# A change to a kernel

A Trainium2 kernel in Tile for eight cores. Each change is traced through the code before it is run; then its result is given, and at the end why.

## The inputs

From the reference program:

~~~python
kernel_name = 'mk_seq_postln_d1_jaxref_r4_c9b5e2'
~~~

The reference program's inputs, by name, type and shape, before any split over the cores:

~~~text
L0_attn_x: bfloat16 [8, 2048, 256]
L0_attn_Wq: bfloat16 [256, 256]
L0_attn_bq: bfloat16 [256]
L0_attn_Wk: bfloat16 [256, 256]
L0_attn_bk: bfloat16 [256]
L0_attn_Wv: bfloat16 [256, 256]
L0_attn_bv: bfloat16 [256]
L0_attn_Wo: bfloat16 [256, 256]
L0_attn_bo: bfloat16 [256]
L0_attn_rw: bfloat16 [16, 16, 64]
L0_ffn_Wg: bfloat16 [256, 1024]
L0_ffn_bg: bfloat16 [1024]
L0_ffn_Wu: bfloat16 [256, 1024]
L0_ffn_bu: bfloat16 [1024]
L0_ffn_Wd: bfloat16 [1024, 256]
L0_ffn_bd: bfloat16 [256]
L0_ffn_Wq: bfloat16 [256, 512]
L0_ffn_keys: bfloat16 [4, 64, 2, 64]
L0_ffn_down_embed: bfloat16 [1024, 256]
L0_ffn_up_embed: bfloat16 [1024, 256]
~~~

## The kernel

This version passes the check below. Lines that stand in the diff are not repeated here, as marked.

~~~python
import concourse.bass as bass
import concourse.tile as tile
from concourse import mybir
from concourse.masks import make_identity
F32 = mybir.dt.float32
BF16 = mybir.dt.bfloat16
I32 = mybir.dt.int32
ALU = mybir.AluOpType
ACTF = mybir.ActivationFunctionType
AX = mybir.AxisListType
def input_shard_spec():
    return {"L0_attn_x": (("core_a", "core_b", "hbm"), None, None)}
def kernel(tc: tile.TileContext, ins: dict, outs: list) -> None:
    nc = tc.nc
    out = outs[0][:]
    x_in = ins["L0_attn_x"][:]
    A = lambda n: ins["L0_attn_" + n][:]
    Fi = lambda n: ins["L0_ffn_" + n][:]
    V, S, P, T = nc.vector, nc.scalar, nc.gpsimd, nc.tensor
    EPS = 1e-6
    LNEPS = 1e-5
    from contextlib import ExitStack
    with ExitStack() as st:
        pool = lambda name, bufs: st.enter_context(tc.sbuf_pool(name=name, bufs=bufs))
        psum = lambda name, bufs: st.enter_context(tc.psum_pool(name=name, bufs=bufs))
        cp = pool("const", 1)
        p2 = pool("p2", 2)
        pa_st = ExitStack()
        pa = pa_st.enter_context(tc.sbuf_pool(name="pa", bufs=1))
        pa3 = pa_st.enter_context(tc.sbuf_pool(name="pa3", bufs=3))
        ps_mm = psum("ps_mm", 3)
        ps_y = psum("ps_y", 2)
# ... lines 33 to 38 stand in the diff
        wk = cp.tile([128, 2, 256], BF16, name="wk")
        wv = cp.tile([128, 2, 256], BF16, name="wv")
        wq = cp.tile([128, 2, 256], BF16, name="wq")
        wo = cp.tile([128, 2, 256], BF16, name="wo")
        rwl = pa.tile([128, 2, 64], BF16, name="rwl")
        brow = cp.tile([128, 2, 256], BF16, name="brow")
# ... lines 45 to 51 stand in the diff
        keys = pa.tile([128, 2, 128], BF16, name="keys")
        ident = cp.tile([128, 128], BF16, name="ident")
        make_identity(nc, ident[:])
        bvb = pa.tile([128, 256], BF16, name="bvb")
        V.memset(brow[:], 0.0)
        w2 = lambda a: a.rearrange("(c p) e -> p c e", p=128)
        vec = lambda a: a.rearrange("(c p) -> c p", p=128)
        ld = nc.sync.dma_start
        ld2 = nc.scalar.dma_start
        ld(out=x_sb[:, 0:4, :], in_=xv[:, 0:4, :])
        ld2(out=wk[:], in_=w2(A("Wk")))
        ld(out=bcol_in[18:20, :], in_=vec(A("bk")))
        ld2(out=bcol_in[16:18, :], in_=vec(A("bq")))
        ld(out=x_sb[:, 4:8, :], in_=xv[:, 4:8, :])
        ld2(out=rwl[:], in_=A("rw").rearrange("(c h) e f -> (h e) c f", c=2))
        ld(out=wv[:], in_=w2(A("Wv")))
        ld2(out=bcol_in[0:8, :], in_=vec(Fi("bg")))
        ld2(out=bcol_in[8:16, :], in_=vec(Fi("bu")))
        ld(out=x_sb[:, 8:12, :], in_=xv[:, 8:12, :])
        ld(out=wq[:], in_=w2(A("Wq")))
        ld(out=x_sb[:, 12:16, :], in_=xv[:, 12:16, :])
        ld(out=bvb[:], in_=A("bv").partition_broadcast(128))
        ld(out=wo[:], in_=w2(A("Wo")))
        ld(out=brow[0:1, 0, :], in_=A("bo").unsqueeze(0))
        ld(out=brow[0:1, 1, :], in_=Fi("bd").unsqueeze(0))
        ld(out=keys[:], in_=w2(Fi("keys").rearrange("h k p n -> (h k) (p n)")))
        for dc in range(2):
            src = Fi("Wq")[dc * 128:(dc + 1) * 128, :].rearrange("d (p h n) -> d p h n", p=2, h=4)
            for pp in range(2):
                ld(out=wfq[:, dc, :, pp, :], in_=src[:, pp])
        ld(out=de[:], in_=w2(Fi("down_embed")))
        ld(out=wg[:], in_=w2(Fi("Wg")))
        ld(out=wu[:], in_=w2(Fi("Wu")))
        ld(out=wd[:], in_=w2(Fi("Wd")))
        ld(out=ue[:], in_=w2(Fi("up_embed")))
        hm_i = cp.tile([128, 8], I32, name="hm_i")
        P.iota(hm_i[:], [[-16, 8]], base=0, channel_multiplier=1)
        hm1 = cp.tile([128, 8], BF16, name="hm1")
        hm = cp.tile([128, 8], BF16, name="hm")
        V.tensor_scalar(out=hm1[:], in0=hm_i[:], scalar1=0.0, scalar2=None, op0=ALU.is_ge)
        V.scalar_tensor_tensor(out=hm[:], in0=hm_i[:], scalar=15.0, in1=hm1[:], op0=ALU.is_le, op1=ALU.mult)
        rwb = cp.tile([128, 2, 8, 64], BF16, name="rwb")
        for c in range(2):
            V.tensor_tensor(out=rwb[:, c], in0=rwl[:, c].unsqueeze(1).to_broadcast([128, 8, 64]),
                            in1=hm[:].unsqueeze(2).to_broadcast([128, 8, 64]), op=ALU.mult)
        rwf = rwb[:].rearrange("p c h f -> p c (h f)")
        ones0 = cp.tile([128, 128], BF16, name="ones0")
        P.memset(ones0[:], 0.0)
        P.memset(ones0[0:1, :], 1.0)
        epsc = cp.tile([128, 128], BF16, name="epsc")
        P.memset(epsc[:], EPS)
        kvm = cp.tile([128, 8, 34], BF16, name="kvm")
        P.memset(kvm[:], 0.0)
        P.memset(kvm[0:64, :, 0:16], 1.0)
        P.memset(kvm[0:64, :, 32:33], 1.0)
        P.memset(kvm[64:128, :, 16:32], 1.0)
        P.memset(kvm[64:128, :, 33:34], 1.0)
        kio = cp.tile([128, 512], I32, name="kio")
        P.iota(kio[:], [[0, 8], [1, 64]], base=0, channel_multiplier=0)
        iotaJ = cp.tile([128, 128, 2], BF16, name="iotaJ")
        P.iota(iotaJ[:], [[1, 128], [0, 2]], base=0, channel_multiplier=0, allow_small_or_imprecise_dtypes=True)
        mhalf = cp.tile([128, 4], F32, name="mhalf")
        P.memset(mhalf[:], -0.5)
        iota8 = cp.tile([128, 8, 32], BF16, name="iota8")
        P.iota(iota8[:], [[1, 8], [0, 32]], base=0, channel_multiplier=0, allow_small_or_imprecise_dtypes=True)
        tokm = cp.tile([128, 4, 32], BF16, name="tokm")
# ... lines 118 to 244 stand in the diff
            V.bn_aggr(out=mv[:], in_=bst[:])
            rs = p3.tile([128, 1], F32, name="rs")
            P.tensor_scalar(out=mv[:, 1:2], in0=mv[:, 1:2], scalar1=LNEPS, scalar2=None, op0=ALU.add)
# ... lines 248 to 443 stand in the diff
~~~

## The check

Each version is built for the chip and then run in the instruction-level simulator with its race detector on. The run must end, and the outputs must be finite and agree with the reference within bounds. A version can fail by a data race, a semaphore race, a deadlock, NaN or inf, wrong values, a read of memory that it has not written, or a refusal by the build. The simulator fills memory that was never written with NaN and refuses most reads of bytes that still belong to an earlier tile. Tile gives a tile its slot at its first write; tiles of one tag take their slots in the order in which the code first writes them, while other ready work may be reordered; a deadlock over slots is found when the kernel is built.

## Change 1, to the kernel above

~~~diff
--- before.py
+++ after.py
@@ -33,6 +33,7 @@
         ps_sm = psum("ps_sm", 2)
         ps_g = psum("ps_g", 1)
         MM = lambda: ps_mm.tile([128, 512], F32, name="mm", tag="mm")
+        SM = lambda shape, dt, name: ps_sm.tile(shape, dt, name=name, tag="sm")
         YY = lambda: ps_y.tile([128, 512], F32, name="yy", tag="yy")
         x_sb = pa.tile([128, 16, 256], BF16, name="x_sb")
         xv = x_in[0].rearrange("(p t) d -> p t d", t=16)
@@ -45,7 +46,7 @@
         bcol_in = pa.tile([32, 128], BF16, name="bcol_in")
         wg = cp.tile([128, 2, 1024], BF16, name="wg")
         wu = cp.tile([128, 2, 1024], BF16, name="wu")
-        de = pa.tile([128, 8, 256], BF16, name="de")
+        de = cp.tile([128, 8, 256], BF16, name="de")
         ue = cp.tile([128, 8, 256], BF16, name="ue")
         wd = cp.tile([128, 8, 256], BF16, name="wd")
         wfq = pa.tile([128, 2, 4, 2, 64], BF16, name="wfq")
@@ -118,127 +119,138 @@
         P.memset(tokm[:], 0.0)
         for q in range(4):
             P.memset(tokm[32 * q:32 * q + 32, q, :], 1.0)
-        bct = ps_sm.tile([128, 32], BF16, name="bct", tag="sm")
-        T.transpose(bct[:, 0:20], bcol_in[0:20, :], ident[0:20, 0:20])
-        bcol = cp.tile([128, 20], F32, name="bcol")
-        V.tensor_copy(out=bcol[:], in_=bct[:, 0:20])
         BG = lambda c: bcol[:, c:c + 1]
         BU = lambda c: bcol[:, 8 + c:9 + c]
         BQ = lambda m: bcol[:, 16 + m:17 + m]
         BK = lambda m: bcol[:, 18 + m:19 + m]
-        onec = cp.tile([128, 1], BF16, name="onec")
-        P.memset(onec[:], 1.0)
         xT = cp.tile([128, 2, 2048], BF16, name="xT")
         vext = pa.tile([128, 16, 8, 34], BF16, name="vext")
         P.memset(vext[:, :, :, 32:34], 1.0)
-        kvx = ps_g.tile([128, 276], F32, name="kvx", tag="g")
-        kv = kvx[:, 0:272].rearrange("p (a b) -> p a b", b=34)
-        xs = kvx[:, 272:274]
-        def make_q(b):
+        bcol = cp.tile([128, 20], F32, name="bcol")
+        kvm2 = cp.tile([128, 8, 32], BF16, name="kvm2")
+        kvx = ps_g.tile([128, 8, 34], F32, name="kvx", tag="g")
+        deT = cp.tile([128, 2, 1024], BF16, name="deT")
+        keyT = cp.tile([128, 2, 128], BF16, name="keyT")
+        wfqT = cp.tile([128, 4, 256], BF16, name="wfqT")
+        wsim = cp.tile([128, 2, 512], BF16, name="wsim")
+        kvb = cp.tile([128, 8, 34], BF16, name="kvb")
+        dp = st.enter_context(tc.tile_pool(name="land", bufs=1, space=bass.MemoryType.DRAM))
+        every = [dp.tile([8, 128, 1024], BF16, name="every%d" % b) for b in range(3)]
+        lastland = [cp.tile([128, 8, 256], BF16, name="ll%d" % t) for t in range(4)]
+        ET = mybir.EngineType
+        qTs, qps = {}, {}
+        def q_chunks(b):
             bs = slice(b * 512, b * 512 + 512)
-            qT = p2.tile([128, 2, 512], BF16, name="qT")
-            for m in range(2):
+            def qT_piece(m):
+                if m == 0:
+                    qTs[b] = p2.tile([128, 2, 512], BF16, name="qT")
+                    qps[b] = p2.tile([128, 8, 512], BF16, name="qp")
                 pp = MM()
                 for dc in range(2):
                     T.matmul(pp[:], wq[:, dc, m * 128:m * 128 + 128], xT[:, dc, bs], start=dc == 0, stop=dc == 1)
-                S.activation(out=qT[:, m, :], in_=pp[:], func=ACTF.Identity, bias=BQ(m), scale=1.0)
-            qp = p2.tile([128, 8, 512], BF16, name="qp")
-            for pr in range(8):
+                S.activation(out=qTs[b][:, m, :], in_=pp[:], func=ACTF.Identity, bias=BQ(m), scale=1.0)
+            def qp_piece(pr):
                 m, r = pr // 4, pr % 4
                 pp = MM()
-                T.matmul(pp[:], rwf[:, m, r * 128:r * 128 + 128], qT[:, m, :], start=True, stop=True)
-                if b == 0 and r % 2:
-                    V.tensor_scalar(out=qp[:, pr, :], in0=pp[:], scalar1=0.0, scalar2=None, op0=ALU.max)
-                else:
-                    S.activation(out=qp[:, pr, :], in_=pp[:], func=ACTF.Relu)
-            return qp
-        for b in range(4):
+                T.matmul(pp[:], rwf[:, m, r * 128:r * 128 + 128], qTs[b][:, m, :], start=True, stop=True)
+                S.activation(out=qps[b][:, pr, :], in_=pp[:], func=ACTF.Relu)
+            return [lambda m=m: qT_piece(m) for m in range(2)] + [lambda p=p: qp_piece(p) for p in range(8)]
+        def x_transpose(b):
             bs = slice(b * 512, b * 512 + 512)
-            tp = ps_sm.tile([128, 2, 512], BF16, name="tp", tag="sm")
+            tp = SM([128, 2, 512], BF16, "tp")
             for t in range(4):
                 for dc in range(2):
                     T.transpose(tp[:, dc, t * 128:t * 128 + 128], x_sb[:, 4 * b + t, dc * 128:dc * 128 + 128], ident[:])
-            V.tensor_copy(out=xT[:, :, bs], in_=tp[:])
-            kT = pa3.tile([128, 2, 512], BF16, name="kT")
+            S.copy(out=xT[:, :, bs], in_=tp[:])
+        kTs = {}
+        def k_proj(b, m):
+            bs = slice(b * 512, b * 512 + 512)
+            if m == 0:
+                kTs[b] = pa.tile([128, 2, 512], BF16, name="kT%d" % (b % 2))
+            pp = YY()
+            for dc in range(2):
+                T.matmul(pp[:], wk[:, dc, m * 128:m * 128 + 128], xT[:, dc, bs], start=dc == 0, stop=dc == 1)
+            S.activation(out=kTs[b][:, m, :], in_=pp[:], func=ACTF.Identity, bias=BK(m), scale=1.0)
+        def v_pair(tt0):
+            vp = YY()
+            for u in range(2):
+                for dc in range(2):
+                    T.matmul(vp[:, u * 256:u * 256 + 256], xT[:, dc, (tt0 + u) * 128:(tt0 + u) * 128 + 128], wv[:, dc, :],
+                             start=dc == 0, stop=dc == 1)
+            S.activation(out=vext[:, tt0:tt0 + 2, :, 0:32].rearrange("p t a b -> p (t a) b"),
+                         in_=vp[:].rearrange("p (a b) -> p a b", b=32), func=ACTF.Copy)
+        kpts = {}
+        def k_feat(tt):
+            b, t = tt // 4, tt % 4
+            kpts[tt] = pa3.tile([128, 2, 4, 128], BF16, name="kpt")
             for m in range(2):
-                kp_ = YY()
+                pp = MM()
+                T.matmul(pp[:], kTs[b][:, m, t * 128:t * 128 + 128], rwf[:, m, :], start=True, stop=True)
+                V.tensor_scalar(out=kpts[tt][:, m].rearrange("p r f -> p (r f)"), in0=pp[:], scalar1=0.0, scalar2=EPS,
+                                op0=ALU.max, op1=ALU.add)
+        def kv_acc(tt):
+            for pr in range(8):
+                T.matmul(kvx[:, pr, :], kpts[tt][:, pr // 4, pr % 4, :], vext[:, tt, pr, :],
+                         start=(tt == 0 and pr == 0), stop=tt == 15, skip_group_check=True)
+        with tc.manual_schedule(engines={ET.PE, ET.Activation, ET.DVE}):
+            x_transpose(0)
+            bct = SM([128, 32], BF16, "bct")
+            T.transpose(bct[:, 0:20], bcol_in[0:20, :], ident[0:20, 0:20])
+            V.tensor_copy(out=bcol[:], in_=bct[:, 0:20])
+            k_proj(0, 0)
+            k_proj(0, 1)
+            q0 = q_chunks(0)
+            for tt in range(16):
+                b = tt // 4
+                if tt % 2 == 0:
+                    v_pair(tt)
+                if b < 3:
+                    if tt % 4 == 1:
+                        x_transpose(b + 1)
+                    elif tt % 4 == 2:
+                        k_proj(b + 1, 0)
+                    elif tt % 4 == 3:
+                        k_proj(b + 1, 1)
+                else:
+                    for _ in range(2):
+                        q0.pop(0)()
+                k_feat(tt)
+                if tt >= 2:
+                    kv_acc(tt - 2)
+            V.tensor_tensor(out=kvm2[:], in0=bvb[:].rearrange("p (a b) -> p a b", b=32), in1=kvm[:, :, 0:32], op=ALU.mult)
+            kv_acc(14)
+            q0.pop(0)()
+            kv_acc(15)
+            q0.pop(0)()
+            t1 = pa.tile([128, 8, 32], F32, name="t1")
+            V.tensor_tensor(out=t1[:], in0=kvm2[:], in1=kvx[:, :, 32:33].to_broadcast([128, 8, 32]), op=ALU.mult)
+            kvf = pa.tile([128, 8, 34], F32, name="kvf")
+            V.tensor_tensor(out=kvf[:], in0=kvx[:], in1=kvm[:], op=ALU.mult)
+            V.tensor_tensor(out=kvb[:, :, 0:32], in0=kvf[:, :, 0:32], in1=t1[:], op=ALU.add)
+            V.tensor_copy(out=kvb[:, :, 32:34], in_=kvf[:, :, 32:34])
+            tp = SM([128, 2, 128], BF16, "tp3")
+            for c in range(2):
+                T.transpose(tp[:, c, :], keys[:, c, :], ident[:])
+            S.copy(out=keyT[:], in_=tp[:])
+            tp = SM([128, 4, 256], BF16, "tp4")
+            for h in range(4):
                 for dc in range(2):
-                    T.matmul(kp_[:], wk[:, dc, m * 128:m * 128 + 128], xT[:, dc, bs], start=dc == 0, stop=dc == 1)
-                S.activation(out=kT[:, m, :], in_=kp_[:], func=ACTF.Identity, bias=BK(m), scale=1.0)
-            for t2 in range(2):
-                vp = YY()
-                for u in range(2):
-                    tt = 4 * b + 2 * t2 + u
-                    for dc in range(2):
-                        T.matmul(vp[:, u * 256:u * 256 + 256], xT[:, dc, tt * 128:tt * 128 + 128], wv[:, dc, :],
-                                 start=dc == 0, stop=dc == 1)
-                tt0 = 4 * b + 2 * t2
-                S.activation(out=vext[:, tt0:tt0 + 2, :, 0:32].rearrange("p t a b -> p (t a) b"),
-                             in_=vp[:].rearrange("p (a b) -> p a b", b=32), func=ACTF.Copy)
-                for u in range(2):
-                    tt = tt0 + u
-                    kpt = pa3.tile([128, 2, 4, 128], BF16, name="kpt")
-                    for m in range(2):
-                        pp = MM()
-                        tk = (2 * t2 + u) * 128
-                        T.matmul(pp[:], kT[:, m, tk:tk + 128], rwf[:, m, :], start=True, stop=True)
-                        o = kpt[:, m].rearrange("p r f -> p (r f)")
-                        if m == 0 or tt % 8 == 0:
-                            V.tensor_scalar(out=o, in0=pp[:], scalar1=0.0, scalar2=None, op0=ALU.max)
-                        else:
-                            S.activation(out=o, in_=pp[:], func=ACTF.Relu)
-                    for pr in range(8):
-                        T.matmul(kv[:, pr, :], kpt[:, pr // 4, pr % 4, :], vext[:, tt, pr, :],
-                                 start=(tt == 0 and pr == 0), stop=False, skip_group_check=True)
-                    for dc in range(2):
-                        T.matmul(xs[:, dc:dc + 1], x_sb[:, tt, dc * 128:dc * 128 + 128], onec[:],
-                                 start=False, stop=(tt == 15), skip_group_check=True)
-        qp0 = make_q(0)
-        xse = pa.tile([128, 2, 128], BF16, name="xse")
-        V.tensor_scalar(out=xse[:], in0=xs.unsqueeze(2).to_broadcast([128, 2, 128]), scalar1=EPS, scalar2=None, op0=ALU.mult)
-        for dc in range(2):
-            T.matmul(kv[:, :, 0:32], xse[:, dc, :], wv[:, dc, :], start=False, stop=dc == 1, skip_group_check=True)
-        ksm = pa.tile([128, 8], F32, name="ksm")
-        V.tensor_scalar(out=ksm[:], in0=kv[:, :, 32], scalar1=EPS * 2048, scalar2=None, op0=ALU.add)
-        t1 = pa.tile([128, 8, 32], F32, name="t1")
-        V.tensor_tensor(out=t1[:], in0=bvb[:].rearrange("p (a b) -> p a b", b=32),
-                        in1=ksm[:].unsqueeze(2).to_broadcast([128, 8, 32]), op=ALU.mult)
-        kvf = pa.tile([128, 8, 34], F32, name="kvf")
-        V.tensor_tensor(out=kvf[:, :, 0:32], in0=kv[:, :, 0:32], in1=t1[:], op=ALU.add)
-        V.tensor_copy(out=kvf[:, :, 32:34], in_=ksm[:].unsqueeze(2).to_broadcast([128, 8, 2]))
-        kvb = cp.tile([128, 8, 34], BF16, name="kvb")
-        V.tensor_tensor(out=kvb[:], in0=kvf[:], in1=kvm[:], op=ALU.mult)
-        deT = cp.tile([128, 2, 1024], BF16, name="deT")
-        for dc in range(2):
-            tp = ps_sm.tile([128, 8, 128], BF16, name="tp2", tag="sm")
-            for c in range(8):
-                T.transpose(tp[:, c, :], de[:, c, dc * 128:dc * 128 + 128], ident[:])
-            V.tensor_copy(out=deT[:, dc, :], in_=tp[:].rearrange("p a b -> p (a b)"))
-        keyT = cp.tile([128, 2, 128], BF16, name="keyT")
-        tp = ps_sm.tile([128, 2, 128], BF16, name="tp3", tag="sm")
-        for c in range(2):
-            T.transpose(tp[:, c, :], keys[:, c, :], ident[:])
-        V.tensor_copy(out=keyT[:], in_=tp[:])
-        wfqT = pa.tile([128, 4, 256], BF16, name="wfqT")
-        tp = ps_sm.tile([128, 4, 256], BF16, name="tp4", tag="sm")
-        for h in range(4):
-            for dc in range(2):
-                T.transpose(tp[:, h, dc * 128:dc * 128 + 128], wfq[:, dc, h].rearrange("d p n -> d (p n)"), ident[:])
-        V.tensor_copy(out=wfqT[:], in_=tp[:])
-        wsim = cp.tile([128, 2, 512], BF16, name="wsim")
-        for dc in range(2):
-            for pp in range(2):
-                wp = MM()
-                for h in range(4):
-                    T.matmul(wp[:, h * 64:h * 64 + 64], wfqT[pp * 64:pp * 64 + 64, h, dc * 128:dc * 128 + 128],
-                             keyT[pp * 64:pp * 64 + 64, h // 2, (h % 2) * 64:(h % 2) * 64 + 64], start=True, stop=True)
-                S.copy(out=wsim[:, dc, pp * 256:pp * 256 + 256], in_=wp[:, 0:256])
-        dp = st.enter_context(tc.tile_pool(name="land", bufs=1, space=bass.MemoryType.DRAM))
-        every = [dp.tile([8, 128, 1024], BF16, name="every%d" % b) for b in range(3)]
-        lastland = [cp.tile([128, 8, 256], BF16, name="ll%d" % t) for t in range(4)]
+                    T.transpose(tp[:, h, dc * 128:dc * 128 + 128], wfq[:, dc, h].rearrange("d p n -> d (p n)"), ident[:])
+            S.copy(out=wfqT[:], in_=tp[:])
+        def wsim_part(dc, pp):
+            wp = MM()
+            for h in range(4):
+                T.matmul(wp[:, h * 64:h * 64 + 64], wfqT[pp * 64:pp * 64 + 64, h, dc * 128:dc * 128 + 128],
+                         keyT[pp * 64:pp * 64 + 64, h // 2, (h % 2) * 64:(h % 2) * 64 + 64], start=True, stop=True)
+            S.copy(out=wsim[:, dc, pp * 256:pp * 256 + 256], in_=wp[:, 0:256])
+        def deT_part(dc, half):
+            tp = ps_mm.tile([128, 4, 128], BF16, name="tp2", tag="mm")
+            for c in range(4):
+                T.transpose(tp[:, c, :], de[:, half * 4 + c, dc * 128:dc * 128 + 128], ident[:])
+            S.copy(out=deT[:, dc, half * 512:half * 512 + 512], in_=tp[:].rearrange("p a b -> p (a b)"))
         pa_st.close()
         p3 = st.enter_context(tc.sbuf_pool(name="p3", bufs=3, reuse_waits="tile"))
-        def ln_tile(yp, dst):
+        def ln_stats(yp):
             bst = p3.tile([128, 6], F32, name="bst")
             V.bn_stats(out=bst[:], in_=yp)
             mv = p3.tile([128, 2], F32, name="mv")
@@ -248,196 +260,286 @@
             P.tensor_tensor(out=rs[:], in0=mv[:, 1:2], in1=mhalf[:, 0:1], op=ALU.pow)
             nm = p3.tile([128, 1], F32, name="nm")
             P.tensor_scalar(out=nm[:], in0=mv[:, 0:1], scalar1=rs[:], scalar2=-1.0, op0=ALU.mult, op1=ALU.mult)
-            S.activation(out=dst, in_=yp, func=ACTF.Identity, scale=rs[:], bias=nm[:])
-        def stage1(b, qp):
-            ob = p2.tile([128, 4, 256], BF16, name="obf")
-            for t in range(4):
-                at = ps_sm.tile([128, 8, 34], F32, name="at", tag="sm")
-                T.matmul(at[:], epsc[:], kvb[:], start=True, stop=False, skip_group_check=True)
-                for pr in range(8):
-                    T.matmul(at[:, pr, :], qp[:, pr, t * 128:t * 128 + 128], kvb[:, pr, :], start=False, stop=pr == 7,
-                             skip_group_check=True)
-                nr = p3.tile([128, 8, 2], F32, name="nr")
-                V.tensor_scalar(out=nr[:], in0=at[:, :, 32:34], scalar1=EPS, scalar2=None, op0=ALU.add)
-                rn = p3.tile([128, 8, 2], F32, name="rn")
-                V.reciprocal(out=rn[:], in_=nr[:])
-                V.tensor_tensor(out=ob[:, t, :].rearrange("p (a h d) -> p a h d", a=8, h=2),
-                                in0=at[:, :, 0:32].rearrange("p a (h d) -> p a h d", h=2),
-                                in1=rn[:].unsqueeze(3).to_broadcast([128, 8, 2, 16]), op=ALU.mult)
-            oT = p2.tile([128, 2, 512], BF16, name="oT")
-            x1 = p2.tile([128, 4, 256], BF16, name="x1")
-            x1T = p2.tile([128, 2, 512], BF16, name="x1T")
-            for t in range(4):
-                ts = slice(t * 128, t * 128 + 128)
-                gs = slice(b * 512 + t * 128, b * 512 + t * 128 + 128)
-                tp = ps_sm.tile([128, 2, 128], BF16, name="tpo", tag="sm")
-                for dc in range(2):
-                    T.transpose(tp[:, dc, :], ob[:, t, dc * 128:dc * 128 + 128], ident[:])
-                S.copy(out=oT[:, :, ts], in_=tp[:])
-                yp = YY()
-                yp = yp[:, 0:256]
-                for dc in range(2):
-                    T.matmul(yp, oT[:, dc, ts], wo[:, dc, :], start=dc == 0, stop=False)
-                T.matmul(yp, ones0[:], brow[:, 0, :], start=False, stop=False)
-                for dc in range(2):
-                    T.matmul(yp[:, dc * 128:dc * 128 + 128], xT[:, dc, gs], ident[:], start=False, stop=dc == 1)
-                ln_tile(yp, x1[:, t, :])
-                tp = ps_sm.tile([128, 2, 128], BF16, name="tpo", tag="sm")
-                for dc in range(2):
-                    T.transpose(tp[:, dc, :], x1[:, t, dc * 128:dc * 128 + 128], ident[:])
-                S.copy(out=x1T[:, :, ts], in_=tp[:])
-            return x1T
-        def topk(b, x1T):
-            tv = p2.tile([128, 2, 16, 8], F32, name="tv")
-            for t in range(4):
-                sp = ps_sm.tile([128, 512], F32, name="sim", tag="sm")
-                for dc in range(2):
-                    T.matmul(sp[:], x1T[:, dc, t * 128:t * 128 + 128], wsim[:, dc, :], start=dc == 0, stop=dc == 1)
-                pk = p3.tile([128, 512], I32, name="pk")
-                V.scalar_tensor_tensor(out=pk[:], in0=sp[:].bitcast(I32), scalar=-64, in1=kio[:],
-                                       op0=ALU.bitwise_and, op1=ALU.bitwise_or)
-                pkf = pk[:].bitcast(F32)
-                for pp in range(2):
-                    for h in range(4):
-                        V.max(out=tv[:, pp, t * 4 + h, :], in_=pkf[:, (pp * 4 + h) * 64:(pp * 4 + h) * 64 + 64])
+            return rs, nm
+        class Blk:
+            pass
+        blk = [Blk() for _ in range(4)]
+        def A1(b, t):
+            B = blk[b]
+            if t == 0:
+                B.ob = p2.tile([128, 4, 256], BF16, name="obf")
+                B.oT = p2.tile([128, 2, 512], BF16, name="oT")
+                B.x1 = p2.tile([128, 4, 256], BF16, name="x1")
+                B.x1T = p2.tile([128, 2, 512], BF16, name="x1T")
+                B.tv = p2.tile([128, 2, 16, 8], F32, name="tv")
+                B.yp, B.ln = {}, {}
+            qp = qps[b]
+            at = SM([128, 8, 34], F32, "at")
+            T.matmul(at[:], epsc[:], kvb[:], start=True, stop=False, skip_group_check=True)
+            for pr in range(8):
+                T.matmul(at[:, pr, :], qp[:, pr, t * 128:t * 128 + 128], kvb[:, pr, :], start=False, stop=pr == 7,
+                         skip_group_check=True)
+            nr = p3.tile([128, 8, 2], F32, name="nr")
+            V.tensor_scalar(out=nr[:], in0=at[:, :, 32:34], scalar1=EPS, scalar2=None, op0=ALU.add)
+            rn = p3.tile([128, 8, 2], F32, name="rn")
+            V.reciprocal(out=rn[:], in_=nr[:])
+            V.tensor_tensor(out=B.ob[:, t, :].rearrange("p (a h d) -> p a h d", a=8, h=2),
+                            in0=at[:, :, 0:32].rearrange("p a (h d) -> p a h d", h=2),
+                            in1=rn[:].unsqueeze(3).to_broadcast([128, 8, 2, 16]), op=ALU.mult)
+        def A2(b, t):
+            B = blk[b]
+            tp = SM([128, 2, 128], BF16, "tpo")
+            for dc in range(2):
+                T.transpose(tp[:, dc, :], B.ob[:, t, dc * 128:dc * 128 + 128], ident[:])
+            S.copy(out=B.oT[:, :, t * 128:t * 128 + 128], in_=tp[:])
+        def A3(b, t):
+            B = blk[b]
+            gs = slice(b * 512 + t * 128, b * 512 + t * 128 + 128)
+            yp = YY()[:, 0:256]
+            T.matmul(yp, ones0[:], brow[:, 0, :], start=True, stop=False)
+            for dc in range(2):
+                T.matmul(yp[:, dc * 128:dc * 128 + 128], xT[:, dc, gs], ident[:], start=False, stop=False)
+            for dc in range(2):
+                T.matmul(yp, B.oT[:, dc, t * 128:t * 128 + 128], wo[:, dc, :], start=False, stop=dc == 1)
+            B.yp[t] = yp
+            B.ln[t] = ln_stats(yp)
+        def A3b(b, t):
+            B = blk[b]
+            rs, nm = B.ln[t]
+            S.activation(out=B.x1[:, t, :], in_=B.yp[t], func=ACTF.Identity, scale=rs[:], bias=nm[:])
+        def A4(b, t):
+            B = blk[b]
+            tp = SM([128, 2, 128], BF16, "tpo")
+            for dc in range(2):
+                T.transpose(tp[:, dc, :], B.x1[:, t, dc * 128:dc * 128 + 128], ident[:])
+            S.copy(out=B.x1T[:, :, t * 128:t * 128 + 128], in_=tp[:])
+        def A5(b, t):
+            B = blk[b]
+            sp = SM([128, 512], F32, "sim")
+            for dc in range(2):
+                T.matmul(sp[:], B.x1T[:, dc, t * 128:t * 128 + 128], wsim[:, dc, :], start=dc == 0, stop=dc == 1)
+            pk = p3.tile([128, 512], I32, name="pk")
+            V.scalar_tensor_tensor(out=pk[:], in0=sp[:].bitcast(I32), scalar=-64, in1=kio[:],
+                                   op0=ALU.bitwise_and, op1=ALU.bitwise_or)
+            pkf = pk[:].bitcast(F32)
+            for pp in range(2):
+                for h in range(4):
+                    V.max(out=B.tv[:, pp, t * 4 + h, :], in_=pkf[:, (pp * 4 + h) * 64:(pp * 4 + h) * 64 + 64])
+        def A_step(b, k, mid=None):
+            if 0 <= k - 3 < 4:
+                A3b(b, k - 3)
+            if 0 <= k < 4:
+                A1(b, k)
+            if 0 <= k - 1 < 4:
+                A2(b, k - 1)
+            if 0 <= k - 2 < 4:
+                A3(b, k - 2)
+            if mid is not None:
+                mid()
+            if 0 <= k - 3 < 4:
+                A4(b, k - 3)
+            if 0 <= k - 4 < 4:
+                A5(b, k - 4)
+        SEGS = [(0, 1, 8, 0), (1, 2, 4, 8), (2, 4, 2, 12), (4, 8, 1, 16)]
+        def K1(b):
+            B = blk[b]
+            tv = B.tv
             ti = p2.tile([128, 2, 16, 8], I32, name="ti")
             V.tensor_scalar(out=ti[:], in0=tv[:].bitcast(I32), scalar1=63, scalar2=None, op0=ALU.bitwise_and)
-            cv = p2.tile([128, 16, 20], F32, name="cv")
-            ci = p2.tile([128, 16, 20], F32, name="ci")
-            cj = p2.tile([128, 16, 20], I32, name="cj")
-            segs = [(0, 1, 8, 0), (1, 2, 4, 8), (2, 4, 2, 12), (4, 8, 1, 16)]
-            for (a0, a1, nb, off) in segs:
+            B.cv = p2.tile([128, 16, 20], F32, name="cv")
+            for (a0, a1, nb, off) in SEGS:
                 na = a1 - a0
                 shp = [128, 16, na, nb]
-                o4 = lambda tl: tl[:, :, off:off + na * nb].rearrange("p g (a b) -> p g a b", a=na)
-                xa = lambda tl: tl[:, 0, :, a0:a1].unsqueeze(3).to_broadcast(shp)
-                yb = lambda tl: tl[:, 1, :, 0:nb].unsqueeze(2).to_broadcast(shp)
-                V.tensor_tensor(out=o4(cv), in0=xa(tv), in1=yb(tv), op=ALU.add)
+                V.tensor_tensor(out=B.cv[:, :, off:off + na * nb].rearrange("p g (a b) -> p g a b", a=na),
+                                in0=tv[:, 0, :, a0:a1].unsqueeze(3).to_broadcast(shp),
+                                in1=tv[:, 1, :, 0:nb].unsqueeze(2).to_broadcast(shp), op=ALU.add)
+            ci = p2.tile([128, 16, 20], F32, name="ci")
             tx = p2.tile([128, 16, 8], F32, name="tx")
             P.tensor_scalar(out=tx[:], in0=ti[:, 0], scalar1=64.0, scalar2=None, op0=ALU.mult)
             ty = p2.tile([128, 16, 8], F32, name="ty")
             P.tensor_copy(out=ty[:], in_=ti[:, 1])
-            for (a0, a1, nb, off) in segs:
+            for (a0, a1, nb, off) in SEGS:
                 na = a1 - a0
                 shp = [128, 16, na, nb]
                 P.tensor_tensor(out=ci[:, :, off:off + na * nb].rearrange("p g (a b) -> p g a b", a=na),
                                 in0=tx[:, :, a0:a1].unsqueeze(3).to_broadcast(shp),
                                 in1=ty[:, :, 0:nb].unsqueeze(2).to_broadcast(shp), op=ALU.add)
-            P.tensor_scalar(out=cj[:], in0=ci[:], scalar1=1023.0, scalar2=None, op0=ALU.min)
+            B.cj = p2.tile([128, 16, 20], I32, name="cj")
+            P.tensor_scalar(out=B.cj[:], in0=ci[:], scalar1=1023.0, scalar2=None, op0=ALU.min)
+        def K2(b):
+            B = blk[b]
             cpk = p2.tile([128, 16, 20], I32, name="cpk")
-            V.scalar_tensor_tensor(out=cpk[:], in0=cv[:].bitcast(I32), scalar=-1024, in1=cj[:],
+            V.scalar_tensor_tensor(out=cpk[:], in0=B.cv[:].bitcast(I32), scalar=-1024, in1=B.cj[:],
                                    op0=ALU.bitwise_and, op1=ALU.bitwise_or)
-            sel = p2.tile([128, 16, 8], F32, name="sel")
+            B.sel = p2.tile([128, 16, 8], F32, name="sel")
             for g in range(16):
-                V.max(out=sel[:, g, :], in_=cpk[:, g, :].bitcast(F32))
+                V.max(out=B.sel[:, g, :], in_=cpk[:, g, :].bitcast(F32))
             df = p2.tile([128, 16, 8], F32, name="df")
-            V.tensor_tensor(out=df[:], in0=sel[:], in1=sel[:, :, 0:1].to_broadcast([128, 16, 8]), op=ALU.subtract)
-            ex = p2.tile([128, 16, 8], F32, name="ex")
-            S.activation(out=ex[:], in_=df[:], func=ACTF.Exp)
-            sm = p2.tile([128, 16], F32, name="smx")
-            V.tensor_reduce(out=sm[:], in_=ex[:], axis=AX.X, op=ALU.add)
-            rc = p2.tile([128, 16], F32, name="rc")
-            V.reciprocal(out=rc[:], in_=sm[:])
-            pb = p2.tile([128, 16, 8], BF16, name="pb")
-            V.tensor_tensor(out=pb[:], in0=ex[:], in1=rc[:].unsqueeze(2).to_broadcast([128, 16, 8]), op=ALU.mult)
+            V.tensor_tensor(out=df[:], in0=B.sel[:], in1=B.sel[:, :, 0:1].to_broadcast([128, 16, 8]), op=ALU.subtract)
+            B.ex = p2.tile([128, 16, 8], F32, name="ex")
+            S.activation(out=B.ex[:], in_=df[:], func=ACTF.Exp)
+        def K3(b):
+            B = blk[b]
+            si = B.sel[:].rearrange("p a b -> p (a b)").bitcast(I32)
             li = p2.tile([128, 128], I32, name="li")
-            V.tensor_scalar(out=li[:], in0=sel[:].rearrange("p a b -> p (a b)").bitcast(I32), scalar1=127, scalar2=None,
-                            op0=ALU.bitwise_and)
+            V.tensor_scalar(out=li[:], in0=si, scalar1=127, scalar2=None, op0=ALU.bitwise_and)
             hi = p2.tile([128, 128], I32, name="hi")
-            V.tensor_scalar(out=hi[:], in0=sel[:].rearrange("p a b -> p (a b)").bitcast(I32), scalar1=7, scalar2=7,
-                            op0=ALU.logical_shift_right, op1=ALU.bitwise_and)
+            V.tensor_scalar(out=hi[:], in0=si, scalar1=7, scalar2=7, op0=ALU.logical_shift_right, op1=ALU.bitwise_and)
             lb = p2.tile([128, 128], BF16, name="lb")
             V.tensor_copy(out=lb[:], in_=li[:])
             hb = p2.tile([128, 128], BF16, name="hb")
             V.tensor_copy(out=hb[:], in_=hi[:])
-            lT = p2.tile([128, 4, 32], BF16, name="lT")
+            B.lT = p2.tile([128, 4, 32], BF16, name="lT")
             hT = p2.tile([128, 4, 32], BF16, name="hT")
+            V.transpose(B.lT[:].rearrange("p a b -> p (a b)"), lb[:])
+            V.transpose(hT[:].rearrange("p a b -> p (a b)"), hb[:])
+            sm = p2.tile([128, 16], F32, name="smx")
+            V.tensor_reduce(out=sm[:], in_=B.ex[:], axis=AX.X, op=ALU.add)
+            rc = p2.tile([128, 16], F32, name="rc")
+            V.reciprocal(out=rc[:], in_=sm[:])
+            pb = p2.tile([128, 16, 8], BF16, name="pb")
+            V.tensor_tensor(out=pb[:], in0=B.ex[:], in1=rc[:].unsqueeze(2).to_broadcast([128, 16, 8]), op=ALU.mult)
             pT = p2.tile([128, 4, 32], BF16, name="pT")
-            V.transpose(lT[:].rearrange("p a b -> p (a b)"), lb[:])
-            V.transpose(hT[:].rearrange("p a b -> p (a b)"), hb[:])
             V.transpose(pT[:].rearrange("p a b -> p (a b)"), pb[:].rearrange("p a b -> p (a b)"))
-            X = p2.tile([128, 4, 8, 32], BF16, name="X")
-            V.tensor_tensor(out=X[:], in0=hT[:].unsqueeze(2).to_broadcast([128, 4, 8, 32]),
+            B.X = p2.tile([128, 4, 8, 32], BF16, name="X")
+            V.tensor_tensor(out=B.X[:], in0=hT[:].unsqueeze(2).to_broadcast([128, 4, 8, 32]),
                             in1=iota8[:].unsqueeze(1).to_broadcast([128, 4, 8, 32]), op=ALU.is_equal)
-            pm = p2.tile([128, 4, 4, 32], BF16, name="pm")
-            P.tensor_tensor(out=pm[:], in0=pT[:].unsqueeze(2).to_broadcast([128, 4, 4, 32]),
+            B.pm = p2.tile([128, 4, 4, 32], BF16, name="pm")
+            P.tensor_tensor(out=B.pm[:], in0=pT[:].unsqueeze(2).to_broadcast([128, 4, 4, 32]),
                             in1=tokm[:].unsqueeze(1).to_broadcast([128, 4, 4, 32]), op=ALU.mult)
-            return lT, X, pm
-        def onehots(t, lT, X, pm):
+            B.Y, B.XP = {}, {}
+        def onehot(b, t):
+            B = blk[b]
             Y = p3.tile([128, 16, 128, 2], BF16, name="Y")
-            lv = lT[:, t, :].rearrange("p (a b) -> p a b", b=2).unsqueeze(2)
+            lv = B.lT[:, t, :].rearrange("p (a b) -> p a b", b=2).unsqueeze(2)
             for hh in range(2):
                 hs = slice(8 * hh, 8 * hh + 8)
                 V.tensor_tensor(out=Y[:, hs], in0=lv[:, hs].to_broadcast([128, 8, 128, 2]),
                                 in1=iotaJ[:].unsqueeze(1).to_broadcast([128, 8, 128, 2]), op=ALU.is_equal)
             XP = p3.tile([128, 8, 4, 32], BF16, name="XP")
-            V.tensor_tensor(out=XP[:], in0=X[:, t].unsqueeze(2).to_broadcast([128, 8, 4, 32]),
-                            in1=pm[:, t].unsqueeze(1).to_broadcast([128, 8, 4, 32]), op=ALU.mult)
-            return Y, XP
-        def stage3(b, x1T, ids):
-            hid = p2.tile([128, 8, 512], BF16, name="hid")
-            Sz = p2.tile([128, 8, 512], BF16, name="Sz")
+            V.tensor_tensor(out=XP[:], in0=B.X[:, t].unsqueeze(2).to_broadcast([128, 8, 4, 32]),
+                            in1=B.pm[:, t].unsqueeze(1).to_broadcast([128, 8, 4, 32]), op=ALU.mult)
+            B.Y[t], B.XP[t] = Y, XP
+        def guz(b, c):
+            B = blk[b]
+            if c == 0:
+                B.hid = p2.tile([128, 8, 512], BF16, name="hid")
+                B.Sz = p2.tile([128, 8, 512], BF16, name="Sz")
+                B.ot = p2.tile([128, 4, 256], BF16, name="ot")
+                B.y2, B.ln2, B.Pt = {}, {}, {}
+            cs_ = slice(c * 128, c * 128 + 128)
+            x1T = B.x1T
+            gp = MM()
+            for dc in range(2):
+                T.matmul(gp[:], wg[:, dc, cs_], x1T[:, dc, :], start=dc == 0, stop=dc == 1)
+            sg = p3.tile([128, 512], BF16, name="sg")
+            S.activation(out=sg[:], in_=gp[:], func=ACTF.Silu, bias=BG(c), scale=1.0)
+            up = MM()
+            for dc in range(2):
+                T.matmul(up[:], wu[:, dc, cs_], x1T[:, dc, :], start=dc == 0, stop=dc == 1)
+            us = p3.tile([128, 512], BF16, name="us")
+            S.activation(out=us[:], in_=up[:], func=ACTF.Identity, bias=BU(c), scale=1.0)
+            P.tensor_tensor(out=B.hid[:, c, :], in0=us[:], in1=sg[:], op=ALU.mult)
+            zp = MM()
+            for dc in range(2):
+                T.matmul(zp[:], deT[:, dc, cs_], x1T[:, dc, :], start=dc == 0, stop=dc == 1)
+            S.activation(out=B.Sz[:, c, :], in_=zp[:], func=ACTF.Silu)
+        def Ghalf(b, t, hh):
+            B = blk[b]
+            if hh == 0:
+                B.Pt[t] = p2.tile([128, 8, 4, 2, 16], BF16, name="Pt")
+            G = ps_g.tile([128, 8, 4, 16], F32, name="G", tag="g")
+            for s in range(16):
+                g = hh * 16 + s
+                T.matmul(G[:, :, :, s], B.Y[t][:, g // 2, :, g % 2], B.XP[t][:, :, :, g], start=True, stop=True)
+            Szv = B.Sz[:].rearrange("p c (t q h s) -> p c t q h s", t=4, q=4, h=2)
+            V.tensor_tensor(out=B.Pt[t][:, :, :, hh, :], in0=G[:], in1=Szv[:, :, t, :, hh, :], op=ALU.mult)
+        def y2_mlp(b, t):
+            B = blk[b]
+            ts = slice(t * 128, t * 128 + 128)
+            yp = YY()[:, 0:256]
+            T.matmul(yp, ones0[:], brow[:, 1, :], start=True, stop=False)
+            for dc in range(2):
+                T.matmul(yp[:, dc * 128:dc * 128 + 128], B.x1T[:, dc, ts], ident[:], start=False, stop=False)
             for c in range(8):
-                cs_ = slice(c * 128, c * 128 + 128)
-                gp = MM()
-                for dc in range(2):
-                    T.matmul(gp[:], wg[:, dc, cs_], x1T[:, dc, :], start=dc == 0, stop=dc == 1)
-                sg = p3.tile([128, 512], BF16, name="sg")
-                S.activation(out=sg[:], in_=gp[:], func=ACTF.Silu, bias=BG(c), scale=1.0)
-                up = MM()
-                for dc in range(2):
-                    T.matmul(up[:], wu[:, dc, cs_], x1T[:, dc, :], start=dc == 0, stop=dc == 1)
-                us = p3.tile([128, 512], BF16, name="us")
-                S.activation(out=us[:], in_=up[:], func=ACTF.Identity, bias=BU(c), scale=1.0)
-                P.tensor_tensor(out=hid[:, c, :], in0=us[:], in1=sg[:], op=ALU.mult)
-                zp = MM()
-                for dc in range(2):
-                    T.matmul(zp[:], deT[:, dc, cs_], x1T[:, dc, :], start=dc == 0, stop=dc == 1)
-                S.activation(out=Sz[:, c, :], in_=zp[:], func=ACTF.Silu)
-            Szv = Sz[:].rearrange("p c (t q h s) -> p c t q h s", t=4, q=4, h=2)
-            ot = p2.tile([128, 4, 256], BF16, name="ot")
+                T.matmul(yp, B.hid[:, c, ts], wd[:, c, :], start=False, stop=False)
+            B.y2[t] = yp
+        def y2_exp(b, t):
+            B = blk[b]
+            yp = B.y2[t]
+            for c in range(8):
+                T.matmul(yp, B.Pt[t][:, c].rearrange("p q h s -> p (q h s)"), ue[:, c, :], start=False, stop=c == 7)
+            B.ln2[t] = ln_stats(yp)
+        def ln2_apply(b, t):
+            B = blk[b]
+            rs, nm = B.ln2[t]
+            S.activation(out=B.ot[:, t, :], in_=B.y2[t], func=ACTF.Identity, scale=rs[:], bias=nm[:])
+        grp = [list(range(8))]
+        def send(b):
+            B = blk[b]
+            with tc.collective(replica_groups=grp, shared_outs=[every[b][:]], sems=1) as cc:
+                (recv,) = cc.sems
+                inc = cc.remote_dma_broadcast_einops(every[b][:], B.ot[:].rearrange("p t d -> p (t d)"), remote_sem=recv,
+                                                     repeat="R p f -> S R p f")
+                cc.wait_inc(recv, inc, acquire=[every[b][:]])
+            ld(out=out.rearrange("r (p t) d -> r p t d", t=16)[:, :, 4 * b:4 * b + 4, :].rearrange("r p t d -> r p (t d)"),
+               in_=every[b][:])
+        def run(f):
+            if f is not None:
+                f()
+        with tc.manual_schedule(engines={ET.PE, ET.Activation, ET.DVE, ET.Pool}):
+            q1 = q_chunks(1)
+            prep = [lambda: wsim_part(0, 0), lambda: wsim_part(0, 1), lambda: wsim_part(1, 0), lambda: wsim_part(1, 1),
+                    lambda: deT_part(0, 0), lambda: deT_part(1, 0), lambda: deT_part(0, 1), lambda: deT_part(1, 1)]
+            for k in range(8):
+                def mid(k=k):
+                    prep[k]()
+                    q1.pop(0)()
+                    if k >= 6:
+                        q1.pop(0)()
+                A_step(0, k, mid)
+            for b in range(4):
+                for k in range(8):
+                    def mid(k=k):
+                        guz(b, k)
+                        if b == 0:
+                            run({0: lambda: K1(0), 1: lambda: K2(0), 2: lambda: K3(0)}.get(k))
+                            run({4: lambda: onehot(0, 0), 5: lambda: onehot(0, 1), 7: lambda: onehot(0, 2)}.get(k))
+                        else:
+                            run({1: lambda: onehot(b, 0), 3: lambda: onehot(b, 1), 5: lambda: onehot(b, 2)}.get(k))
+                    if b < 3:
+                        A_step(b + 1, k, mid)
+                    else:
+                        mid()
+                    if b > 0 and k == 1:
+                        send(b - 1)
+                qn = q_chunks(b + 2) if b < 2 else []
+                if b == 3:
+                    lastcc = tc.collective(replica_groups=grp, shared_outs=[l[:] for l in lastland], sems=4)
+                    cc = lastcc.__enter__()
+                for t in range(4):
+                    Ghalf(b, t, 0)
+                    y2_mlp(b, t)
+                    if t == 0:
+                        onehot(b, 3)
+                    Ghalf(b, t, 1)
+                    for _ in range(3):
+                        if qn:
+                            qn.pop(0)()
+                    if t > 0:
+                        ln2_apply(b, t - 1)
+                        if b == 3:
+                            inc = cc.remote_dma_broadcast_einops(lastland[t - 1][:], blk[b].ot[:, t - 1, :],
+                                                                 remote_sem=cc.sems[t - 1], repeat="R p f -> S p R f")
+                            cc.wait_inc(cc.sems[t - 1], inc, acquire=[lastland[t - 1][:]])
+                    y2_exp(b, t)
+                    if b < 3:
+                        run({0: lambda: K1(b + 1), 1: lambda: K2(b + 1), 2: lambda: K3(b + 1)}.get(t))
+                ln2_apply(b, 3)
+                if b == 3:
+                    inc = cc.remote_dma_broadcast_einops(lastland[3][:], blk[b].ot[:, 3, :],
+                                                         remote_sem=cc.sems[3], repeat="R p f -> S p R f")
+                    cc.wait_inc(cc.sems[3], inc, acquire=[lastland[3][:]])
+                    lastcc.__exit__(None, None, None)
             for t in range(4):
-                Y, XP = onehots(t, *ids)
-                Pt = p2.tile([128, 8, 4, 2, 16], BF16, name="Pt")
-                for hh in range(2):
-                    G = ps_g.tile([128, 8, 4, 16], F32, name="G", tag="g")
-                    for s in range(16):
-                        g = hh * 16 + s
-                        T.matmul(G[:, :, :, s], Y[:, g // 2, :, g % 2], XP[:, :, :, g], start=True, stop=True)
-                    V.tensor_tensor(out=Pt[:, :, :, hh, :], in0=G[:], in1=Szv[:, :, t, :, hh, :], op=ALU.mult)
-                ts = slice(t * 128, t * 128 + 128)
-                yp = YY()
-                yp = yp[:, 0:256]
-                for c in range(8):
-                    T.matmul(yp, hid[:, c, ts], wd[:, c, :], start=c == 0, stop=False)
-                T.matmul(yp, ones0[:], brow[:, 1, :], start=False, stop=False)
-                for dc in range(2):
-                    T.matmul(yp[:, dc * 128:dc * 128 + 128], x1T[:, dc, ts], ident[:], start=False, stop=False)
-                for c in range(8):
-                    T.matmul(yp, Pt[:, c].rearrange("p q h s -> p (q h s)"), ue[:, c, :], start=False, stop=c == 7)
-                ln_tile(yp, ot[:, t, :])
-            grp = [list(range(8))]
-            if b < 3:
-                with tc.collective(replica_groups=grp, shared_outs=[every[b][:]], sems=1) as cc:
-                    (recv,) = cc.sems
-                    inc = cc.remote_dma_broadcast_einops(every[b][:], ot[:].rearrange("p t d -> p (t d)"), remote_sem=recv,
-                                                         repeat="R p f -> S R p f")
-                    cc.wait_inc(recv, inc, acquire=[every[b][:]])
-                ld(out=out.rearrange("r (p t) d -> r p t d", t=16)[:, :, 4 * b:4 * b + 4, :].rearrange("r p t d -> r p (t d)"),
-                   in_=every[b][:])
-            else:
-                with tc.collective(replica_groups=grp, shared_outs=[l[:] for l in lastland], sems=4) as cc:
-                    for t in range(4):
-                        inc = cc.remote_dma_broadcast_einops(lastland[t][:], ot[:, t, :], remote_sem=cc.sems[t],
-                                                             repeat="R p f -> S p R f")
-                        cc.wait_inc(cc.sems[t], inc, acquire=[lastland[t][:]])
-                for t in range(4):
-                    ld(out=out.rearrange("r (p t) d -> p r t d", t=16)[:, :, 4 * b + t, :], in_=lastland[t][:])
-        prev = None
-        for b in range(4):
-            x1T = stage1(b, qp0 if b == 0 else make_q(b))
-            yx = topk(b, x1T)
-            if prev is not None:
-                stage3(*prev)
-            prev = (b, x1T, yx)
-        stage3(*prev)
+                ld(out=out.rearrange("r (p t) d -> p r t d", t=16)[:, :, 12 + t, :], in_=lastland[t][:])
~~~

### Trace

1. Hunks in the diff's order.
(a) Adds `SM`, a helper for PSUM tag "sm" (2 slots).
(b) `de` goes from `pa` to `cp`.
(c) `onec` and the `xs`/`xse`/`ksm` path leave. `kvx` becomes [128,8,34]. `kvm2`, `wfqT` join `cp`; `deT`, `keyT`, `wsim`, `kvb`, `every`, `ll%d` are created earlier. `kT` becomes `kT0`/`kT1` in `pa`. Phase one runs in a manual order over PE, Activation, DVE.
(d) `deT_part` and `wsim_part` run after `pa_st.close()`; `deT_part` uses tag "mm".
(e) stage1, topk and stage3 split into A1..A5, K1..K3, `onehot`, `guz`, `Ghalf`, `y2_*`, interleaved over blocks; sends are moved.

2. PSUM: 3 (mm) + 2 (yy) + 2 (sm) + 1 (g) = 8 banks, unchanged. `kvx` is 8·34·4 = 1088 bytes; "tp2" is 4·128·2 = 1024; "tp" and "tp4" are 2048. Each fits its 2 KiB bank.

3. Accumulation in `kvx`: `start=(tt == 0 and pr == 0)` clears the bank's bits once. The next seven column groups find clear bits and overwrite, then add, as the Trainium skill describes for disjoint columns. Nothing else starts a group in that bank until `G` takes the slot, after the reads by `t1` and `kvf`. The order is sound.

4. Do the numbers still mean the same? EPS is now added in `k_feat` (`op1=ALU.add`), so the sum over 2048 tokens carries it for both V and the ones columns. The bv part is `kvm2` times column 32; `kvm2` is already masked, `kvf` is masked by `kvm`. Before, the mask came after the sum. The result is equal up to rounding.

5. Phase-one trips. Before the loop: `x_transpose(0)`, `bcol`, `k_proj(0,0)` and `k_proj(0,1)`. tt=0: `v_pair(0)`, `k_feat(0)`. tt=1: `x_transpose(1)`. tt=2: `k_proj(1,0)`, `kv_acc(0)`. tt=4: `v_pair(4)` reads `xT` of block 1, written at tt=1. tt=6: `k_proj(2,0)` rewrites `kT0`, last read by `k_feat(3)`. For `kpt` (3 slots), `k_feat(3)` needs slot 0, released by `kv_acc(0)` at tt=2. tt=12..15 pops 8 of 10 `q0` pieces and the last two follow, so `qps[0]` is complete.

6. Which `pa` tiles are read after the close? `wsim_part` reads `wfqT` and `keyT` (both `cp`), `deT_part` reads `de` (now `cp`), `q_chunks` reads `wq`, `xT`, `rwb` (all `cp`). `x_sb`, `keys`, `wfq`, `bvb`, `vext` have no later reader. This explains the moves, and those moves cost space that must be counted.

7. Slot order in the long phase. Could `onehot(b, 3)` hang? It needs the `Y` slot of t=0 (3 slots), and it stands in code before `Ghalf(b, 0, 1)`, which still reads `Y[0]`. On PE those matmuls need the `G` bank, released by the DVE multiply of `Ghalf(b, 0, 0)`, which precedes `onehot(b, 3)` on DVE. PE does not need `Y[3]`, so it goes on, `Y[0]` is freed, and DVE follows. With order kept per engine there is no cycle; whether the manual schedule orders across engines is not printed.

8. Tag "yy" in the tail: `y2_mlp(b,1)` opens while `y2[0]` is live, two slots. `ln2_apply(b,0)` precedes `y2_mlp(b,2)`. In A_step, `A3b(k-3)` precedes `A3(k-2)`. `q1` pops 6 + 4 = 10; `qn` is guarded by `if qn`. `qps[2]` takes the slot of `qps[0]`, whose last reader is `A1(0,3)`. These hold.

9. SBUF sum, bytes per partition, with tiles rounded to 32 bytes. `cp` after:
five weight-like tiles (`wk`, `wv`, `wq`, `wo`, `brow`) 5120; `ident` 256; `wg`, `wu`, `ue`, `wd` 16384; `hm_i`, `hm1`, `hm` 96; `rwb` 2048; `ones0`, `epsc` 512; `kvm`, `kvb` 1088; `kio` 2048; `iotaJ`, `iota8` 1024; `mhalf` 32; `tokm` 256; `bcol` 96; `xT` 8192; `deT` 4096; `keyT` 512; `wsim` 2048; four `ll` 16384. That is 60192. New: `de` 4096, `wfqT` 2048, `kvm2` 512, total 66848. Before, with `onec` 32, it was 60224.

10. `p2`, one buffer: `obf`, `oT`, `x1`, `x1T` 8192; `tv`, `ti` 2048; `cv`, `ci`, `cj`, `cpk` 5120; `tx`, `ty`, `sel`, `df`, `ex`, `li`, `hi` 3584; `smx`, `rc` 128; `pb`, `lb`, `hb`, `lT`, `hT`, `pT` 1536; `X` 2048; `pm` 1024; `hid`, `Sz` 16384; `ot`, `Pt`, `qT` 6144; `qp` 8192. Sum 54400, times 2 = 108800, the same tiles in both versions.

11. `p3`, one buffer: `bst`, `mv`, `rs`, `nm` 128; `nr`, `rn` 128; `pk` 2048; `Y` 8192; `XP` 2048; `sg`, `us` 2048. Sum 14592, times 3 = 43776. `p3` replaces `pa`/`pa3`, so it stands on `cp` and `p2`.

12. Totals: before, 60224 + 108800 + 43776 = 212800. After, 66848 + 108800 + 43776 = 219424. The Trainium skill's SBUF page gives 224 KiB active less 16 KiB of descriptor scratch, about 208 KiB = 212992 bytes. The old kernel fits with 192 bytes to spare. The new one is 6432 bytes over. Unrounded, the new total is still 219096. No `p2` or `p3` tile was dropped; the removed `xse` and `ksm` were `pa`, which does not set the peak.

13. Could the limit be the full 224 KiB = 229376? Then it fits. The old total, just under 208 KiB, with one-time tiles such as `de` and `wfqT` placed in `pa`, agrees with the lower limit.

14. Forecast: the ordering, accumulation and lifetimes traced hold, with `onehot(b, 3)` the riskiest wait. The fault expected first is at the build: `p3` cannot be placed once `de`, `wfqT` and `kvm2` sit in `cp`. The doubt that remains is the exact usable size.

Verdict before the run: the build refuses it (chance of passing: 35 in 100).

### Result

The version was refused by the build.

~~~text
ValueError: Not enough space for pool "p3" with 42.75 kb per partition, max_allocated=0 in MemoryType.SB. There was 36.3125 kb per partition left
Pool allocated at kernel.py:285
~~~

## Trying a fix

Steps 9 to 12 found it. `p3` needs 42.75 kb, which is 43776 bytes; 36.3125 kb, 37184, are left. The lack is 6592, against 6656 from `de`, `wfqT`, `kvm2`. Reusing `p2` slots keeps the late preparation; `kvm2` can end with `pa`.

~~~diff
--- before.py
+++ after.py
@@ -47,5 +47,5 @@
         wg = cp.tile([128, 2, 1024], BF16, name="wg")
         wu = cp.tile([128, 2, 1024], BF16, name="wu")
-        de = cp.tile([128, 8, 256], BF16, name="de")
+        de = p2.tile([128, 8, 256], BF16, name="de", tag="hid")
         ue = cp.tile([128, 8, 256], BF16, name="ue")
         wd = cp.tile([128, 8, 256], BF16, name="wd")
@@ -128,9 +128,9 @@
         P.memset(vext[:, :, :, 32:34], 1.0)
         bcol = cp.tile([128, 20], F32, name="bcol")
-        kvm2 = cp.tile([128, 8, 32], BF16, name="kvm2")
+        kvm2 = pa.tile([128, 8, 32], BF16, name="kvm2")
         kvx = ps_g.tile([128, 8, 34], F32, name="kvx", tag="g")
         deT = cp.tile([128, 2, 1024], BF16, name="deT")
         keyT = cp.tile([128, 2, 128], BF16, name="keyT")
-        wfqT = cp.tile([128, 4, 256], BF16, name="wfqT")
+        wfqT = p2.tile([128, 4, 256], BF16, name="wfqT", tag="Sz")
         wsim = cp.tile([128, 2, 512], BF16, name="wsim")
         kvb = cp.tile([128, 8, 34], BF16, name="kvb")
@@ -424,6 +424,6 @@
             B = blk[b]
             if c == 0:
-                B.hid = p2.tile([128, 8, 512], BF16, name="hid")
-                B.Sz = p2.tile([128, 8, 512], BF16, name="Sz")
+                B.hid = p2.tile([128, 8, 512], BF16, name="hid", tag="hid")
+                B.Sz = p2.tile([128, 8, 512], BF16, name="Sz", tag="Sz")
                 B.ot = p2.tile([128, 4, 256], BF16, name="ot")
                 B.y2, B.ln2, B.Pt = {}, {}, {}
~~~

`cp` loses 6656 bytes and `p2` does not grow, so `p3` finds 43840 bytes for 43776: 64 to spare. `de` and `wfqT` hold one slot each of `hid` and `Sz`; block 0 takes the other, and block 1 needs the first only after all `deT_part` and `wsim_part` reads. `kvm2` is read before `pa` closes. What remains is a fault hidden by the refusal, such as the wait of `onehot(b, 3)` or the collective kept open over the tail. Chance of passing: 77 in 100.

The patched version passed the check.

The run confirms that the three moves free enough space and that no second fault follows; the patched version was not run on a chip. The patch cures the fault: `p2` does not grow, and the late `wsim_part` and `deT_part` stay. By the try's count 64 bytes remain. Running both before `pa_st.close()` with `de`, `wfqT` and `kvm2` in `pa` would also take the same 6656 bytes from `cp`, but lose that lateness; `de` and `wfqT` alone are 6144 bytes, less than the 6592 that lack. No hunk was tested alone.

## Why change 1 failed

The rule comes from the message: a pool must fit in what the open pools leave. `const` (`cp`) and `p2` stay open to the end, and `p3` opens after `pa_st.close()`, so it reuses the bytes of `pa` and `pa3`. Before the change, `de` and `wfqT` were in `pa` and read before that close, so they took nothing from `p3`. The change puts both in `cp` and adds `kvm2` there, a new tile of 512 bytes.

On a chip. The build refuses this version, so no program exists and nothing reaches a chip.

The trace in hindsight. Steps 9 to 12 decided it: the growth of `cp`, the unchanged `p2`, and the size of `p3`, which the message confirms exactly.

Step 12 is false in "6432 bytes over": the message gives 43776 − 37184 = 6592. Its "192 bytes to spare" for the old kernel takes the full 212992 as available; if the same 160 bytes are missing there, 32 remain, which no run shows. The tile sums themselves recount correctly. The printed lines do not show where the 160 go.

The doubt of step 13 is settled: 175648 + 37184 = 212832, so the usable size is near 208 KiB and not 229376.

Step 7 left the cross-engine order of the manual schedule open; the patched version keeps those lines, was built and passed. No second fault showed.

To carry over. When a change moves tiles from a pool that closes early into one that stays open, or adds tiles there, add up in bytes the permanent pools and the pool opened after the close, buffers included.
